# A change to a kernel

A Trainium2 kernel in raw Bass. Each change is traced through the code before it is run; then its result is given, and at the end why.

## The inputs

From the reference program:

~~~python
kernel_name = 'mk_gps_d1_gnn_r8_a39a78'
~~~

The reference program's inputs, by name, type and shape:

~~~text
x: float32 [6250, 256]
src: int32 [100000]
dst: int32 [100000]
L0_gnn_W: float32 [256, 256]
L0_gnn_conv_bias: float32 [256]
L0_gnn_ln_weight: float32 [256]
L0_gnn_ln_bias: float32 [256]
L0_gnn_prelu_a: float32 [1]
L0_mix_t: float32 [4]
L0_mix_w_qkv: float32 [256, 384]
L0_mix_mem_kv: float32 [2, 4, 32, 4]
L0_mix_w_out: float32 [128, 256]
L0_mix_b_out: float32 [256]
L0_mix_g_out: float32 [256]
L0_mix_g_pre: float32 [256]
L0_ffn_gamma: float32 [256]
L0_ffn_beta: float32 [256]
L0_ffn_Wr: float32 [256, 8]
L0_ffn_br: float32 [8]
L0_ffn_W1: float32 [8, 256, 512]
L0_ffn_b1: float32 [8, 512]
L0_ffn_W2: float32 [8, 512, 256]
L0_ffn_b2: float32 [8, 256]
~~~

## The kernel

This version passes the check below. Parts that the changes do not touch are left out, as marked.

~~~python
import concourse.bass as bass
from concourse import mybir
from contextlib import ExitStack
f32, i32, bf16, f16 = mybir.dt.float32, mybir.dt.int32, mybir.dt.bfloat16, mybir.dt.float16
ALU, ACT, AX = mybir.AluOpType, mybir.ActivationFunctionType, mybir.AxisListType
P = 128
N, E, D = 6250, 100000, 256
NX, HID, EPS = 8, 512, 1e-5
HEADS, DH, MEM = 4, 32, 4
KC = D // P
HC = HID // P
T = -(-N // P)
TAIL = N - (T - 1) * P
NP = T * P
GC = 4
GE = GC * P
NG = -(-E // GE)
GH = NG // 2
WIN = 96
NC = NG * GC
OHC = 14
OHB = NC // OHC
DBLK = ((0, 27), (27, 38), (38, 46), (46, 53), (53, 59), (59, 65), (65, 70))
ND = DBLK[-1][1]
NDB = len(DBLK)
DW = 8
DLIM = P - DW
MD = ND * GC
GQ = NG - ND
FIRST = (1 - GQ) % 4
ZR = 6
WC = 2
NWC = -(-T // WC)
ACCW = N + P
assert ACCW >= (N // WIN + 1) * WIN and ND < GH and NG == 2 * GH and NG == 4 * T and NC % (2 * OHC) == 0 and T % 4 == 1
PADNODE = 8191
SW = -(-N // WIN)
NTILE = (2 * N + NX * (P - 1)) // P
NSTEP = NTILE + 1
assert (NTILE - 1) % 4 == 0
IB = 7
NB = 7
assert 2 * T == 2 * NB * IB
ZS = 16
UN = 4
U = T // UN
W1ROW = KC * HID + HC
def build(nc, a_x, a_src, a_dst, a_gw, a_cb, a_lnw, a_lnb, a_pre, a_wqkv, a_mk, a_mv, a_wout, a_bout,
          a_gout, a_gpre, a_gamma, a_beta, a_wr, a_br, a_w1, a_w2, a_b2, a_out):
    table = nc.dram_tensor("table", (N, D), f32, kind="Internal").ap()
    outside = nc.dram_tensor("outside", (P, NC), f32, kind="Internal").ap()
    results = nc.dram_tensor("results", (2 * N + NTILE * P, D), f32, kind="Internal").ap()
    with ExitStack() as ctx:
        def sb(name, shape, dt=f32):
            return ctx.enter_context(nc.sbuf_tensor(name, shape, dt))
        def semaphore(phase, name):
            phase.append(nc.alloc_semaphore(name))
            return phase[-1]
        def over(phase):
            nc.clear_and_free_semaphores(phase)
            nc.all_engine_barrier()
        R1 = sb("R1", [P, T * D])
        R2 = sb("R2", [P, KC * NP])
        R3 = sb("R3", [P, KC * ACCW])
        RG = sb("RG", [P, 4 * W1ROW])
        x_all = R1[:, 0:T * D].rearrange("p (t f) -> p t f", f=D)
        zT = R2[:, :].rearrange("p (k n) -> p k n", k=KC)
        y_all = x_all
        o_all = x_all
        adj = [R1[:, b * T * P:(b + 1) * T * P].rearrange("p (j n) -> p j n", n=P) for b in range(2)]
        def o_tile(t):
            return zT[:, :, bass.ds(t * P, P)]
        def halved(ap):
            return ap.rearrange("p (k n) -> p k n", k=KC)
        acc = R3[:, :].rearrange("p (k n) -> p k n", k=KC)
        grows = RG[:, 0:16 * D].rearrange("p (s f) -> p s f", f=D)
        dstrel = sb("dstrel", [P, NG + 1, GC])
        dslow = R1[:, 0:NC].rearrange("p (g c) -> p g c", c=GC)
        gw = RG[:, 4 * D:6 * D].rearrange("p (k n) -> p k n", k=KC)
        cbias, lnw, lnb = (RG[:, k * D:(k + 1) * D] for k in (6, 7, 8))
        stats = RG[:, 9 * D:9 * D + 6 * T].rearrange("p (t s) -> p t s", s=6)
        mv = RG[:, 9 * D + 6 * T:9 * D + 8 * T].rearrange("p (t s) -> p t s", s=2)
        srci = sb("srci", [P, NG, GC], i32)
        idxb = sb("idxb", [P, GC], i32)
        base_i = sb("base_i", [1, NG], i32)
        off_i = sb("off_i", [1, GC, GH], i32)
        first_i = sb("first_i", [1, GH], i32)
        slo = sb("slo", [P, MD])
        iokey = sb("iokey", [P, T * DW], f16)
        ohk = sb("ohk", [P, 2, T * DW], bf16)
        ohs = sb("ohs", [P, 3, P], bf16)
        zrow = sb("zrow", [P, ZR, D])
        vsl = sb("vsl", [P, 2, P + 1])
        flag_i = sb("flag_i", [1, 1], i32)
        ident = sb("ident", [P, P])
        ones = sb("ones", [P, P])
        tri = sb("tri", [P, P])
        iwin = sb("iwin", [P, P])
        valid = sb("valid", [P, 1])
        negbig = sb("negbig", [P, 1])
        wqkv = sb("wqkv", [P, KC, 384])
        gpre = sb("gpre", [P, KC])
        gamma = sb("gamma", [P, KC])
        beta = sb("beta", [P, KC])
        wr = sb("wr", [P, KC, NX])
        wout = sb("wout", [P, D])
# ... lines 107 to 174 left out
        with nc.Block() as block:
            pads = semaphore(phase, "p_pads")
            e_in = semaphore(phase, "p_edges_in")
            x_in = [semaphore(phase, f"p_x_in{k}") for k in range(7)]
# ... lines 179 to 294 left out
            def _(pool):
# ... lines 296 to 316 left out
                for a, b in DBLK:
# ... lines 318 to 442 left out
                ch.done(nc.vector.tensor_scalar(flag_i[0:1, :], small[0:1, 0:1], float(WIN), None, ALU.is_ge))
                v.wait_ge(const, 2)
                order = ch.n
                with nc.vector.Fori(0, OHB // 2) as i:
                    for k in range(2):
                        m = i * 2 + k
                        v.wait_ge(oh_free, m + 1)
                        lo = loB[:, bass.ds(m * OHC, OHC)].unsqueeze(1)
                        hi = hiB[:, bass.ds(m * OHC, OHC)].unsqueeze(1)
                        nc.vector.tensor_tensor(ohlo[k], lo.to_broadcast([P, P, OHC]), iox, ALU.is_equal)
                        nc.vector.tensor_tensor(ohhi[k], hi.to_broadcast([P, T, OHC]), iox[:, 0:T, :],
                                                ALU.is_equal).then_inc(oh_ok, 1)
                def rsqrt3(outs):
                    v.sem_inc(root_in, 1)
                    v.wait_ge(root_ok, 1)
                    ch.done(nc.vector.reciprocal(root3, root3))
                    ch.done(nc.vector.tensor_tensor(tmp3, root3, root3, ALU.mult))
                    ch.done(nc.vector.tensor_tensor(tmp3, tmp3, val3, ALU.mult))
                    ch.done(nc.vector.tensor_scalar(tmp3, tmp3, -0.5, 1.5, ALU.mult, ALU.add))
                    for k, out in enumerate(outs):
                        piece = slice(k * T, (k + 1) * T)
                        ch.done(nc.vector.tensor_tensor(out, root3[:, piece], tmp3[:, piece], ALU.mult))
                ch.n = order
                v.wait_ge(sum_ok, 2 * T + 1)
                var = sc[:, :]
                ch.done(nc.vector.tensor_scalar(var, ssq[:, :], 1.0 / D, None, ALU.mult))
                ch.done(nc.vector.tensor_scalar(val3[:, 0:T], var, EPS, None, ALU.add))
                ch.done(nc.vector.reciprocal(val3[:, T:2 * T], val3[:, 0:T]))
                ch.done(nc.vector.tensor_tensor(val3[:, T:2 * T], val3[:, T:2 * T], var, ALU.mult))
                ch.done(nc.vector.tensor_scalar(val3[:, T:2 * T], val3[:, T:2 * T], float(D), 1e-24, ALU.mult,
                                                ALU.max))
                v.wait_ge(deg_ok, 1)
                ch.done(nc.vector.tensor_scalar(deg[:, :], ps[7][:, 0:T], 1.0, None, ALU.add))
                ch.done(nc.vector.tensor_copy(val3[:, 2 * T:3 * T], deg[:, :]))
                rsqrt3((rstd[:, :], cq[:, :], dinv[:, :]))
                ch.done(nc.vector.tensor_tensor(zs_s[:, :], rstd[:, :], dinv[:, :], ALU.mult))
                ch.done(nc.vector.tensor_tensor(zs_b[:, :], negmean, zs_s[:, :], ALU.mult))
                v.sem_inc(aff_ok, 1)
                ch.done(nc.vector.tensor_tensor(sc[:, :], deg[:, :], dinv[:, :], ALU.mult))
                ch.done(nc.vector.scalar_tensor_tensor(cq[:, :], cq[:, :], float(D) ** 0.5, sc[:, :], ALU.mult,
                                                       ALU.mult))
                ch.done(nc.vector.tensor_scalar(x1s[:, :], rstd[:, :], 1.0, None, ALU.add))
                ch.done(nc.vector.tensor_tensor(x1b[:, :], negmean, rstd[:, :], ALU.mult))
                v.wait_ge(const, 4)
                ch.done(nc.vector.tensor_scalar(negbig[:, :], valid[:, :], 1e30, -1e30, ALU.mult, ALU.add))
                v.wait_ge(w_in, 16 * 12)
                for k in range(KC):
                    ch.done(nc.vector.tensor_scalar(wqkv[:, k, :], wqkv[:, k, :], gpre[:, k:k + 1], None, ALU.mult))
                v.wait_ge(slow_out, 16)
                def keep(t, u):
                    v.wait_ge(zt_ps, t + 1)
                    nc.vector.tensor_copy(zT[:, :, bass.ds(t * P, P)],
                                          ps[u][:, 0:D].rearrange("p (k n) -> p k n", k=KC)).then_inc(zt_ok, 1)
                with nc.vector.Fori(0, U) as i:
                    for u in range(UN):
                        if u % 2 == 1:
                            v.wait_ge(zt_ps, i * UN + (u + 1))
                            nc.vector.tensor_copy(acc[:, :, bass.ds((i * UN + u) * P, P)],
                                                  ps[u][:, 0:D].rearrange("p (k n) -> p k n", k=KC))
                        keep(i * UN + u, u)
                keep(T - 1, 0)
        over(phase)
        rs = cq
        negM = small[:, 1:2]
        mrow = slotb[:, 0, 0:P]
        emk = small[:, 4:4 + MEM]
        emT = sb("emT", [MEM, P])
        mvT = sb("mvT", [MEM, P + 1])
        cn = slotb[:, 0, P:2 * P]
        cnT = slotb[:, 1, 0:P]
        key = dstrel[:, 0:ND, :].rearrange("p g c -> p (g c)")
        zero16 = slotb[:, 1, P:2 * P].bitcast(bf16)
        spare = slot[:, 2:4, :].rearrange("p s f -> p (s f)")
        hotk = [ohk[:, 0, :], ohk[:, 1, :], spare[:, 0:196].bitcast(bf16), spare[:, 196:392].bitcast(bf16)]
        hots = [ohs[:, 0, :], ohs[:, 1, :], ohs[:, 2, :], spare[:, 392:392 + P // 2].bitcast(bf16)]
        xring = [slot[:, 0, :], slot[:, 1, :], slotb[:, 0, :]]
        XR = len(xring)
        junk = slotb[:, 1, 0:P].bitcast(bf16)
        psK = [ps[2], ps[3]]
        psD = ps[4]
        psA = [ps[5][:, 0:D], ps[6][:, 0:D]]
        psQ, psT, psO = ps[5][:, 0:P], ps[6][:, 0:P], ps[7][:, 0:D]
        psC = ps[7]
        A0, A1 = 0, 16
        C0, C1 = 18, 45
        B0, B1 = 48, 100
        D0, D1 = 102, GQ
        BUILT = (0, 45, 63, 76, 88, 98, 108, 116)
        USED = (45, 63, 76, 88, 98, 108, 116, GQ - 1)
        def share(q, lo, hi, n):
            if not lo <= q < hi:
                return range(0)
            return range(n * (q - lo) // (hi - lo), n * (q - lo + 1) // (hi - lo))
        def quarter(seq, r):
            seq = list(seq)
            return seq[(len(seq) * r + 2) // 4:(len(seq) * (r + 1) + 2) // 4]
        def chunks(q):
            for (g0, g1), lo, hi in zip(DBLK, BUILT, BUILT[1:]):
                for m in share(q, lo, hi, (g1 - g0) * GC):
                    yield g0 * GC + m
        def products(q):
            for b in range(NDB):
                for j in share(q, USED[b], USED[b + 1], T):
                    yield b, j
        def block_rows(b):
            return adj[b % 2][:, T - KC:T, :]
        def block_of(m):
            return next(b for b, (g0, g1) in enumerate(DBLK) if m < g1 * GC)
        phase = []
        with nc.Block() as block:
            got = [semaphore(phase, f"a_rows{k}") for k in range(16)]
            pe_done = semaphore(phase, "a_group_multiplied")
            s_ok = semaphore(phase, "a_onehots")
            acc_ok = semaphore(phase, "a_group_added")
            key_ok = semaphore(phase, "a_chunk_onehots")
            cnt_ps = semaphore(phase, "a_chunk_counted")
            cnt_ok = semaphore(phase, "a_chunk_added")
            clear = semaphore(phase, "a_counts_cleared")
            z_in = [semaphore(phase, f"a_z_rows{k}") for k in range(ZR)]
            z_used = semaphore(phase, "a_z_rows_used")
            blk_cp = semaphore(phase, "a_block_rows_copied")
            blk_t = semaphore(phase, "a_block_turned")
            blk_ok = semaphore(phase, "a_block_added")
            k_ps = semaphore(phase, "a_keys_psum")
            k_max = semaphore(phase, "a_keys_max")
            kv_ps = semaphore(phase, "a_kv_psum")
            v_ok = semaphore(phase, "a_values_copied")
            ks_ok = semaphore(phase, "a_keys_less_max")
            ex_ok = semaphore(phase, "a_keys_exp")
            cx_ok = semaphore(phase, "a_context_added")
            m_ok = semaphore(phase, "a_max_ready")
            mem_ok = semaphore(phase, "a_memory_exp")
            mid_pe = semaphore(phase, "a_setup_products")
            mid_dve = semaphore(phase, "a_setup_vector")
            q_ps = semaphore(phase, "a_q_psum")
            q_top = semaphore(phase, "a_q_max")
            q_sub = semaphore(phase, "a_q_less_max")
            q_exp = semaphore(phase, "a_q_exp")
            q_sum = semaphore(phase, "a_q_sum")
            q_inv = semaphore(phase, "a_q_sum_inverse")
            q_n = semaphore(phase, "a_q_normed")
            qt_ps = semaphore(phase, "a_qT_psum")
            qt_ok = semaphore(phase, "a_qT_copied")
            o_ps = semaphore(phase, "a_o_psum")
            o_ok = semaphore(phase, "a_o_ready")
            sq_ok = semaphore(phase, "a_o_squared")
            xs_in = [semaphore(phase, f"a_x{k}") for k in range(XR)]
            xb_ok = semaphore(phase, "a_x_plus_norm")
            on_ok = semaphore(phase, "a_attention_normed")
            res_ok = semaphore(phase, "a_residual_summed")
            root_in = semaphore(phase, "a_root_in")
            root_ok = semaphore(phase, "a_root_done")
            dv = semaphore(phase, "a_dve_order")
            late = semaphore(phase, "a_late_weights_in")
            @block.sync
            def _(sp):
                def z_rows(b, j):
                    i = b * T + j
                    if i >= ZR:
                        sp.wait_ge(z_used, i - ZR + 1)
                    n = P if j < T - 1 else TAIL
                    sp.dma_start(zrow[0:n, i % ZR, :], table[j * P:j * P + n, :]).then_inc(z_in[i % ZR], 16)
                def x_tile(t):
                    if t >= XR:
                        sp.wait_ge(res_ok, t - XR + 1)
                    if t < T - 1:
                        sp.dma_start(xring[t % XR], a_x[t * P:(t + 1) * P, :]).then_inc(xs_in[t % XR], 16)
                    else:
                        sp.dma_start(xring[t % XR][0:TAIL, :], a_x[t * P:N, :]).then_inc(xs_in[t % XR], 16)
                for q in range(-2, GQ - 2):
                    for b, j in products(q + 2):
                        z_rows(b, j)
                    for t in share(q + 2, D0, D1, T):
                        x_tile(t)
                sp.wait_ge(pe_done, GQ - 2)
# ... lines 618 to 620 left out
                sp.wait_ge(pe_done, GQ - 1)
# ... lines 622 to 624 left out
            def _(pool):
                for q in range(GQ):
                    if q >= 4:
                        pool.wait_ge(pe_done, q - 3)
                    for c in range(GC):
                        s = 4 * ((q + FIRST) % 4) + c
                        nc.gpsimd.indirect_dma_start(
                            out=grows[:, s, :], out_offset=None, in_=table,
                            in_offset=bass.IndirectOffsetOnAxis(ap=srci[:, ND + q, c:c + 1], axis=0),
                        ).then_inc(got[s], 16)
            @block.tensor
            def _(pe):
# ... lines 637 to 655 left out
                def product(b, j):
                    i = b * T + j
                    pe.wait_ge(z_in[i % ZR], i // ZR * 16 + 16)
                    if j == 0:
                        pe.wait_ge(cnt_ok, DBLK[b][1] * GC)
# ... lines 661 to 707 left out
                def attention(q, r):
                    for t in quarter(share(q, A0, A1, T), r):
                        keys(t)
                    if q == A1 and r == 2:
                        pe.wait_ge(mid_dve, 1)
                        nc.tensor.transpose(psC[:, 0:P], cn, ident[:, :]).then_inc(mid_pe, 1)
                    if q == A1 + 1 and r == 2:
# ... lines 715 to 719 left out
                    if q == C0 and r == 0:
# ... lines 721 to 723 left out
                    for s in quarter(share(q, C0, C1, T + 1), r):
# ... lines 725 to 728 left out
                    if q == C1 + 1 and r == 2:
                        pe.wait_ge(mid_dve, 4)
                        nc.tensor.transpose(psT, cn, ident[:, :]).then_inc(mid_pe, 1)
                    if q == C1 + 2 and r == 2:
# ... lines 733 to 735 left out
                    for s in quarter(share(q, B0, B1, T + 3), r):
# ... lines 737 to 742 left out
                for q in range(GQ):
                    if q in USED[1:]:
                        turn_block(USED.index(q) - 1)
# ... lines 746 to 754 left out
            def _(act):
# ... lines 756 to 792 left out
                for q in range(GQ):
                    if q in USED[1:] and USED.index(q) - 1 < NDB - 2:
                        b = USED.index(q) - 1
# ... lines 796 to 798 left out
                    for r in range(4):
# ... lines 800 to 804 left out
                        if q == A1 and r == 2:
                            act.wait_ge(m_ok, 1)
                            act.activation(emk, mk[:, :], ACT.Exp, bias=negM).then_inc(mem_ok, 1)
                        for s in quarter(share(q, C0, C1, T + 1), r):
# ... lines 809 to 811 left out
                        for s in quarter(share(q, B0, B1, T + 3), r):
# ... lines 813 to 818 left out
                        if q == B1 and r == 0:
# ... lines 820 to 822 left out
                        for t in quarter(share(q, D0, D1, T), r):
                            x_plus_norm(t)
            @block.vector
            def _(v):
# ... lines 827 to 842 left out
                def add_block(b, groups):
                    at = nc.vector.value_load(first_i[0:1, DBLK[b][0]:DBLK[b][0] + 1], min_val=0, max_val=N - 1)
# ... lines 845 to 854 left out
                def chunk_add(m):
# ... lines 856 to 860 left out
                    if m == DBLK[b][0] * GC:
# ... lines 862 to 917 left out
                def attention(q, r):
                    for t in quarter(share(q, A0, A1, T), r):
                        keys_max(t)
                    if q == A1 and r == 2:
# ... lines 922 to 931 left out
                    if q == A1 + 1 and r == 2:
# ... lines 933 to 938 left out
                    for s in quarter(share(q, C0, C1, T + 1), r):
                        if s < T:
                            keys_less_max(s)
                    if q == C1 and r == 2:
# ... lines 943 to 954 left out
                    if q == C1 + 1 and r == 2:
# ... lines 956 to 958 left out
                    if q == C1 + 2 and r == 2:
# ... lines 960 to 962 left out
                    for s in quarter(share(q, B0, B1, T + 3), r):
# ... lines 964 to 975 left out
                    if q == B1 and r == 0:
# ... lines 977 to 979 left out
                    if q == B1 + 1 and r == 0:
# ... lines 981 to 987 left out
                    for t in quarter(share(q, D0, D1, T), r):
# ... lines 989 to 991 left out
                    if q == GQ - 1 and r == 3:
# ... lines 993 to 1011 left out
                for q in range(GQ):
                    if q in USED[1:]:
                        add_block(blocks, q - 1)
                        blocks += 1
                    for r in range(4):
# ... lines 1017 to 1023 left out
                        if r == 2 and q + 1 < GQ:
                            onehots(q + 1)
                add(GQ - 1, blocks)
        over(phase)
        phase = []
        with nc.Block() as block:
# ... lines 1030 to 1045 left out
            def _(pool):
                flag = nc.gpsimd.value_load(flag_i[0:1, 0:1], min_val=0, max_val=1)
                with nc.gpsimd.If(flag > 0):
                    with nc.gpsimd.Fori(0, NG) as g:
# ... lines 1050 to 1054 left out
                        for c in range(GC):
                            nc.gpsimd.indirect_dma_start(
                                out=grows[:, c, :], out_offset=None, in_=table,
                                in_offset=bass.IndirectOffsetOnAxis(ap=idxb[:, c:c + 1], axis=0),
# ... lines 1059 to 1560 left out
        yr = R2[:, 4 * D:8 * D].rearrange("p (s f) -> p s f", s=4)
# ... lines 1562 to 1564 left out
        with nc.Block() as block:
            x_in = [semaphore(phase, f"e_x{k}") for k in range(4)]
# ... lines 1567 to 1572 left out
            y_out = [semaphore(phase, f"e_y_stored{k}") for k in range(4)]
# ... lines 1574 to 1596 left out
                                                   ident[:, :])
                    last.then_inc(xt_ps, 1)
                def hidden(t, s, turn):
                    pe.wait_ge(w_in[s], turn * 16 + 16)
                    pe.wait_ge(u_ok, t + 3)
                    pe.wait_ge(h_ok, t + 3)
                    for h in range(HC):
                        for k in range(KC):
                            last = nc.tensor.matmul(psH[s % 2][:, h * P:(h + 1) * P],
                                                    w1r[:, s, k * HID + h * P:k * HID + (h + 1) * P],
                                                    ur[:, s % 2, k, :], start=k == 0, stop=k == KC - 1)
                    last.then_inc(h_ps, 1)
                def rows(t, s):
                    e = nc.tensor.value_load(eid_i[0:1, bass.ds(t, 1)], min_val=0, max_val=NX - 1)
                    pe.wait_ge(h_ok, t + 5)
                    pe.wait_ge(y_ok, t + 1)
                    for h in range(HC):
                        last = nc.tensor.matmul(psY[s % 2][:, 0:D], hr[:, s % 2, h, :],
                                                w2_sb[:, bass.ds(e, 1), h, :].rearrange("p a f -> p (a f)"),
                                                start=h == 0, stop=h == HC - 1)
                    last.then_inc(y_ps, 1)
                flip(0, 0, 0)
                flip(1, 1, 0)
                hidden(0, 0, 0)
                with nc.tensor.Fori(0, LOOPS) as i:
                    for u in range(4):
                        flip(i * 4 + (u + 2), (u + 2) % 4, i + (u + 2) // 4)
                        hidden(i * 4 + (u + 1), (u + 1) % 4, i + (u + 1) // 4)
                        rows(i * 4 + u, u)
                rows(NTILE - 1, 0)
            @block.scalar
            def _(act):
                act.sem_inc(h_ok, 4)
                def gelu(t, s):
                    act.wait_ge(h_ps, t + 1)
                    act.wait_ge(y_ps, t + 1)
                    for h in range(HC):
                        last = act.activation(hr[:, s % 2, h, :], psH[s % 2][:, h * P:(h + 1) * P], ACT.Gelu,
                                              bias=w1r[:, s, KC * HID + h:KC * HID + h + 1])
                    last.then_inc(h_ok, 1)
                gelu(0, 0)
                with nc.scalar.Fori(0, LOOPS) as i:
                    for u in range(4):
                        gelu(i * 4 + (u + 1), (u + 1) % 4)
            @block.vector
            def _(v):
                v.sem_inc(y_ok, 2)
                def widen(t, s):
                    v.wait_ge(xt_ps, t + 1)
                    for k in range(KC):
                        last = nc.vector.tensor_scalar(ur[:, s % 2, k, :], psX[s % 2][:, k * P:(k + 1) * P],
                                                       gamma[:, k:k + 1], beta[:, k:k + 1], ALU.mult, ALU.add)
                    last.then_inc(u_ok, 1)
                def bias(t, s, turn):
                    e = nc.vector.value_load(eid_i[0:1, bass.ds(t, 1)], min_val=0, max_val=NX - 1)
                    v.wait_ge(y_ps, t + 3)
                    if not (isinstance(turn, int) and turn == 0):
                        v.wait_ge(y_out[s], turn * 16)
                    nc.vector.tensor_tensor(yr[:, s, :], psY[s % 2][:, 0:D],
                                            b2s[:, bass.ds(e, 1), :].rearrange("p a f -> p (a f)"),
                                            ALU.add).then_inc(y_ok, 1)
                widen(0, 0)
                widen(1, 1)
                v.wait_ge(b2_in, 16)
                for t in range(4):
                    widen(t + 2, (t + 2) % 4)
                    bias(t, t, 0)
                with nc.vector.Fori(1, LOOPS) as i:
                    for u in range(4):
                        widen(i * 4 + (u + 2), (u + 2) % 4)
                        bias(i * 4 + u, u, i)
                bias(NTILE - 1, 0, LOOPS)
            @block.gpsimd
            def _(pool):
                def gather(t):
                    pool.wait_ge(u_ok, max(t - 1, 1))
                    nc.gpsimd.indirect_dma_start(
                        out=xr[:, t % 4, :], out_offset=None, in_=table,
                        in_offset=bass.IndirectOffsetOnAxis(ap=gat[:, t:t + 1], axis=0)).then_inc(x_in[t % 4], 16)
                def scatter(t):
                    pool.wait_ge(y_ok, t + 3)
                    nc.gpsimd.indirect_dma_start(
                        out=results, out_offset=bass.IndirectOffsetOnAxis(ap=sct[:, t:t + 1], axis=0),
                        in_=yr[:, t % 4, :], in_offset=None).then_inc(y_out[t % 4], 16)
                for t in range(4):
                    gather(t)
                for t in range(NTILE):
                    if t + 4 < NTILE:
                        gather(t + 4)
                    elif t + 4 == NTILE:
                        pool.wait_ge(u_ok, NTILE - 1)
                        nc.gpsimd.indirect_dma_start(
                            out=xr[:, 1, :], out_offset=None, in_=table,
                            in_offset=bass.IndirectOffsetOnAxis(ap=gat[:, 0:1], axis=0)).then_inc(x_in[1], 16)
                    scatter(t)
                for s in range(4):
                    pool.wait_ge(y_out[s], 16 * (LOOPS + (1 if s == 0 else 0)))
        over(phase)
        RS = 24
        pairs = R2[:, 0:RS * 2 * D].rearrange("p (s f) -> p s f", s=RS)
        assert T % RS == 1
        phase = []
        with nc.Block() as block:
            got = [semaphore(phase, f"o_rows{k}") for k in range(RS)]
            mid = semaphore(phase, "o_first_added")
            ok = semaphore(phase, "o_ready")
            stored = [semaphore(phase, f"o_stored{k}") for k in range(RS)]
            @block.sync
            def _(sp):
                def load(t, s, n=P):
                    sp.dma_start(pairs[0:n, s, :], results[bass.ds(t * (2 * P), 2 * n), :]
                                 .rearrange("(p k) f -> p (k f)", k=2)).then_inc(got[s], 16)
                for s in range(RS):
                    load(s, s)
                for i in range(1, T // RS):
                    for s in range(RS):
                        sp.wait_ge(stored[s], i * 16)
                        load(i * RS + s, s)
                sp.wait_ge(stored[0], T // RS * 16)
                load(T - 1, 0, TAIL)
            @block.vector
            def _(v):
                def combine(t, s, turn, n=P):
                    v.wait_ge(got[s], turn * 16 + 16)
                    x1 = o_all[0:n, bass.ds(t, 1), :].rearrange("p a f -> p (a f)")
                    nc.vector.scalar_tensor_tensor(slotb[0:n, s % 2, :], pairs[0:n, s, 0:D], w1c[0:n, bass.ds(t, 1)],
                                                   x1, ALU.mult, ALU.add).then_inc(mid, 1)
                    v.wait_ge(mid, t + 1)
                    nc.vector.scalar_tensor_tensor(pairs[0:n, s, 0:D], pairs[0:n, s, D:2 * D],
                                                   w2c[0:n, bass.ds(t, 1)], slotb[0:n, s % 2, :], ALU.mult,
                                                   ALU.add).then_inc(ok, 1)
                with nc.vector.Fori(0, T // RS) as i:
                    for s in range(RS):
                        combine(i * RS + s, s, i)
                combine(T - 1, 0, T // RS, TAIL)
            @block.scalar
            def _(act):
                with nc.scalar.Fori(0, T // RS) as i:
                    for s in range(RS):
                        act.wait_ge(ok, i * RS + (s + 1))
                        act.dma_start(a_out[bass.ds((i * RS + s) * P, P), :], pairs[:, s, 0:D]).then_inc(stored[s], 16)
                act.wait_ge(ok, T)
                act.dma_start(a_out[(T - 1) * P:N, :], pairs[0:TAIL, 0, 0:D]).then_inc(stored[0], 16)
                for s in range(RS):
                    act.wait_ge(stored[s], 16 * (T // RS + (1 if s == 0 else 0)))
def kernel(x, src, dst, L0_gnn_W, L0_gnn_conv_bias, L0_gnn_ln_weight, L0_gnn_ln_bias, L0_gnn_prelu_a, L0_mix_t,
           L0_mix_w_qkv, L0_mix_mem_kv, L0_mix_w_out, L0_mix_b_out, L0_mix_g_out, L0_mix_g_pre, L0_ffn_gamma,
           L0_ffn_beta, L0_ffn_Wr, L0_ffn_br, L0_ffn_W1, L0_ffn_b1, L0_ffn_W2, L0_ffn_b2):
    import numpy as np
    import concourse.bacc as bacc
    from concourse.bass_utils import run_bass_kernel_spmd
    def halves(a):
        return np.asarray(a).reshape(KC, P).T.reshape(-1)
    memory = np.asarray(L0_mix_mem_kv).reshape(2, HEADS * DH, MEM)
    w1 = np.asarray(L0_ffn_W1).reshape(NX, KC, P, HID).transpose(0, 2, 1, 3).reshape(NX, P, KC * HID)
    b1 = np.asarray(L0_ffn_b1).reshape(NX, HC, P).transpose(0, 2, 1)
    w2 = np.asarray(L0_ffn_W2).reshape(NX, HC, P, D).transpose(2, 0, 1, 3).reshape(P, NX * HC * D)
    ins = {
        "x": x, "src": src, "dst": dst, "gw": L0_gnn_W, "cb": L0_gnn_conv_bias, "lnw": L0_gnn_ln_weight,
        "lnb": L0_gnn_ln_bias, "pre": L0_gnn_prelu_a, "wqkv": L0_mix_w_qkv, "mk": memory[0], "mv": memory[1],
        "wout": L0_mix_w_out, "bout": L0_mix_b_out, "gout": L0_mix_g_out, "gpre": halves(L0_mix_g_pre),
        "gamma": halves(L0_ffn_gamma), "beta": halves(L0_ffn_beta), "wr": L0_ffn_Wr, "br": L0_ffn_br,
        "w1": np.concatenate([w1, b1], axis=2), "w2": w2, "b2": np.asarray(L0_ffn_b2).reshape(-1),
    }
    nc = bacc.Bacc("TRN2", target_bir_lowering=False, num_devices=1)
    arrays, args = {}, []
    for name, a in ins.items():
# ... lines 1764 to 1770 left out
~~~

## The check

Each version is built for the chip and then run in the instruction-level simulator with its race detector on. The run must end, and the outputs must be finite and agree with the reference within bounds. A version can fail by a data race, a semaphore race, a deadlock, NaN or inf, wrong values, a read of memory that it has not written, or a refusal by the build. The simulator fills memory that was never written with NaN and refuses most reads of bytes that still belong to an earlier tile. The race detector takes semaphore waits and drains, with what follows from them, as order. Queue order serves between TensorE's matmuls and transposes, except in the row-tile case below; on another engine it does not order a compute instruction's write after an earlier compute instruction's read, whatever the distance. It also counts as data races, when nothing orders them, two engines on one PSUM bank and 32-partition quadrant, reads included; two matmuls from different row tiles of one tiling mode into one bank and quadrant; and two Pool instructions in which different Q7 cores both read or both write the same 16 partitions, the cores being counted from each operand's start partition. A wait on an engine's compute instruction covers its earlier compute instructions. Most reads of SBUF or PSUM bytes last written under another tensor's name are refused, padding included.

## Change 1, to the kernel above

~~~diff
--- before.py
+++ after.py
@@ -1677,7 +1677,7 @@
                     pool.wait_ge(y_ok, t + 3)
                     nc.gpsimd.indirect_dma_start(
                         out=results, out_offset=bass.IndirectOffsetOnAxis(ap=sct[:, t:t + 1], axis=0),
-                        in_=yr[:, t % 4, :], in_offset=None).then_inc(y_out[t % 4], 16)
+                        in_=yr[:, t % 4, :], in_offset=None, compute_op=ALU.add).then_inc(y_out[t % 4], 16)
                 for t in range(4):
                     gather(t)
                 for t in range(NTILE):
~~~

### Trace

1. The diff has one hunk. In `scatter(t)` of the Pool block of the expert phase, the indirect DMA from `yr[:, t % 4, :]` to rows of `results` chosen by `sct[:, t:t + 1]` gains `compute_op=ALU.add`. Destination, offsets, source and the `y_out[t % 4]` increment of 16 stay. No buffer, shape or semaphore is added.

2. Is the operand legal? The DMA is issued from `nc.gpsimd`, so it is a SWDGE DMA. The Trainium skill's page on DMA ties per-element accumulate to SWDGE, and the rule is met. `results` is declared `f32`, and `yr` is a view of `R2`, which `sb` allocates as f32 by default, so no cast joins the add. Whether the builder accepts this keyword is not shown by the printed lines. Nothing printed speaks against it.

3. Sizes: `N = 6250`, `NX*(P-1) = 1016`, so `NTILE = (12500 + 1016)//128 = 13516//128 = 105`. `results` has 12500 + 105*128 = 25940 rows. With 105*128 = 13440 slots, at least 940 slots are padding. The extra `NTILE * P` rows leave room for one private row per slot. How `sct` is filled is left out, so uniqueness of the padding rows cannot be read off. The 12500 real rows are each read once by `load`, as pairs.

4. Does the source side keep its order? For t = 0, `pool.wait_ge(y_ok, 3)`: two come from `v.sem_inc(y_ok, 2)` and the third from `bias(0, 0, 0)`, so `yr[:, 0, :]` is complete. For t = 50, the wait is for 53, met by bias 50. For t = 104, the wait is for 107, met by `bias(NTILE - 1, 0, LOOPS)`. Reuse of slot s waits `v.wait_ge(y_out[s], turn * 16)`: bias 4 waits for `y_out[0]` at 16. The final value for s = 0 is `16 * (LOOPS + 1)`. With `NTILE - 1 = 104` and four tiles per trip, `LOOPS` is 26, giving 27 scatters on slot 0. The counts are unchanged, so no hang comes from them.

5. Can two accumulates overlap on one row? Nothing orders scatter 0 against scatter 1: each waits only on `y_ok`. The DMA page warns that an accumulate reads its destination and writes later with nothing held between. This harms only rows named twice. Real result rows are one per (node, choice), since `combine` takes two separate rows per node with weights `w1c` and `w2c`. The earlier plain scatters were equally unordered with each other, and a repeated row there would already have been an unordered pair of writes. A race stays possible only through the unseen `sct` padding.

6. What does the new read find? A plain scatter only writes the destination. The add reads each named row first. Who wrote those bytes? `results` is created as `nc.dram_tensor("results", ..., kind="Internal").ap()`, which gives no contents. The printed accesses are this scatter and the later `load` in the output phase. No printed line stores zeros to it. Many lines between 1059 and 1560 are left out, so a clearing store cannot be excluded there absolutely.

7. Would the passing kernel have had a reason to clear it? Each of the 12500 real rows is replaced by its one scatter before `load` reads it, and padding rows are never loaded: the last `load` begins at row 2*128*48 = 12288 and takes 2*106 = 212 rows, ending at 12500. A clear would be useless work over 25940 * 1 KiB, about 25 MiB. The suspicion therefore follows through: scatter 0 reads unwritten DRAM, filled with NaN.

8. Following the value: NaN + `yr` is NaN, and stored. If nothing stops the run first, `pairs[0:n, s, 0:D]` then carries NaN; `scalar_tensor_tensor` multiplies by `w1c` and adds `x1`, still NaN. The second does the same with `w2c`, and `a_out` receives NaN in every row. Zero weights would not rescue it, since NaN times zero is NaN.

9. Weighing: the ordering, the counts and the engine rule hold on the printed lines. The fault certain on every schedule, absent an unseen clear, is that the first accumulating scatter folds in never-written NaN. It may be reported as an unwritten read, but the mechanism described is a NaN fill carried through the add. A race over padding rows ranks lower. The forecast is NaN on the way to the output.

Verdict before the run: it produces NaN or inf (chance of passing: 4 in 100).

### Result

The version produced NaN or inf.

~~~text
NonfiniteError: results has 65536 nan elements, 100%
~~~

## Trying a fix

Steps 6 to 8 found this fault. The accumulating scatter reads `results`, which no printed line clears. The message's 65536 elements, 100% NaN, equal the 2 * 128 rows of 256 floats that one full `load` of the output phase reads. A repair must zero all 25940 rows before scatter 0; before the first phase, `R2` is likely still unused.

~~~diff
--- before.py
+++ after.py
@@ -173,4 +173,25 @@
         LASTG = E - (NG - 1) * GE
         phase = []
+        ZK = 20
+        ZROWS = 2 * N + NTILE * P
+        assert ZROWS % ZK == 0
+        wipe = []
+        with nc.Block() as block:
+            blank = semaphore(wipe, "r_blank")
+            wiped = semaphore(wipe, "r_wiped")
+            @block.gpsimd
+            def _(pool):
+                nc.gpsimd.memset(R2[:, 0:ZK * D], 0.0).then_inc(blank, 1)
+            @block.sync
+            def _(sp):
+                sp.wait_ge(blank, 1)
+                count = 0
+                for a in range(0, ZROWS, ZK * P):
+                    n = min(P, (ZROWS - a) // ZK)
+                    sp.dma_start(results[a:a + n * ZK, :].rearrange("(p k) f -> p (k f)", k=ZK),
+                                 R2[0:n, 0:ZK * D]).then_inc(wiped, 16)
+                    count += 16
+                sp.wait_ge(wiped, count)
+        over(wipe)
         with nc.Block() as block:
             pads = semaphore(phase, "p_pads")
~~~

Ten stores of 2560 rows and one of 340 cover 25940 rows exactly; the wait for 176 and the barrier in `over` put them before every scatter. Each add then starts from zero. No SBUF is added, and two semaphores are freed again. The remaining risks are left-out lines that fill `R2` before the first block, padding indices in `sct` that repeat, and an objection to the accumulate itself. A pass is likely. Chance of passing: 82 in 100.

The patched version passed the check.

The pass confirms that adding onto cleared rows is correct in the check; the patched version was not run on a chip. It cures the fault and keeps the accumulate. "must zero all 25940 rows" is too strong: the printed loads end at row 12500. That `R2` was free rested on left-out lines. The clear overlaps no phase; a block just before the expert phase was another place, untested.

## Why change 1 failed

The rule that decides is on the Trainium skill's DMA page: an accumulate reads its destination and writes it later. The check supplies NaN for bytes never written. Before the change, the plain scatter overwrote each loaded row, so its old contents did not matter.

A chip would be harmed too: each row would take in whatever that memory held before. Not run on a chip.

The trace in hindsight. The forecast was right. Steps 6 and 7 decided it. Both rested partly on left-out lines, where a clearing store could have stood; the message settles that none did for the rows reported.

Step 5 is false in "The earlier plain scatters were equally unordered with each other": scatter t + 4 follows scatter t, since `bias` waits on `y_out[s]` and the scatter then waits on `y_ok`. Since `y_ok` counts the biases in turn, every later scatter follows scatter t as well; only scatters fewer than four tiles apart can lack an order.

Step 8 is unproven in "`a_out` receives NaN in every row": the message stops at `results`, and no run shows the `a_out` of the unpatched version. The padding race that step 5 left possible did not show: the patched version keeps the accumulating scatters and passed with the race detector on, for the inputs of the check.

To carry over. When a DMA changes from plain to accumulate, look for the store that initialises every destination row that is later read; a buffer that was only ever overwritten has none.
